# A change to a kernel

A Trainium2 kernel in Tile for eight cores. Each change is traced through the code before it is run; then its result is given, and at the end why.

## The inputs

From the reference program:

~~~python
kernel_name = 'mk_audio_tower_d1_tok_audfeat256_r4_5776eb'
~~~

The reference program's inputs, by name, type and shape, before any split over the cores:

~~~text
x: bfloat16 [8, 750, 64]
L0_tok_w_real: bfloat16 [64, 64, 16]
L0_tok_w_imag: bfloat16 [64, 64, 16]
L0_tok_phases: bfloat16 [16]
L0_attn_W_ih_0: bfloat16 [256, 64]
L0_attn_W_hh_0: bfloat16 [256, 256]
L0_attn_b_ih_0: bfloat16 [256]
L0_attn_b_hh_0: bfloat16 [256]
L0_attn_W_ih_1: bfloat16 [256, 256]
L0_attn_W_hh_1: bfloat16 [256, 256]
L0_attn_b_ih_1: bfloat16 [256]
L0_attn_b_hh_1: bfloat16 [256]
L0_attn_fc_w: bfloat16 [64, 256]
L0_attn_fc_b: bfloat16 [64]
L0_ffn_w1s: bfloat16 [255, 64]
L0_ffn_b1s: bfloat16 [255]
L0_ffn_w2s: bfloat16 [255, 64, 64]
L0_ffn_b2s: bfloat16 [255, 64]
~~~

## The kernel

This version passes the check below.

~~~python
import itertools
import concourse.bass as bass
import concourse.tile as tile
from concourse import mybir
from concourse.masks import make_identity
F32, BF, F16, I32 = mybir.dt.float32, mybir.dt.bfloat16, mybir.dt.float16, mybir.dt.int32
A = mybir.AluOpType
AF = mybir.ActivationFunctionType
AX = mybir.AxisListType
ET = mybir.EngineType
L, C, CP = 12, 62, 63
WARM = 14
TOL = 2.0 ** -9
NT = 6
PIECES = ((0, 2), (2, 4), (4, 5), (5, 6))
def input_shard_spec():
    return {"x": (("core_a", "core_b", "hbm"), None, None)}
def kernel(tc, ins, outs):
    nc = tc.nc
    out = outs[0]
    g = lambda n: ins["L0_" + n][tuple(slice(None) for _ in ins["L0_" + n].shape)]
    x = ins["x"][:, :, :]
    mm = nc.tensor.matmul
    with tc.sbuf_pool(name="const", bufs=1) as cp:
        T = lambda shape, dt, name: cp.tile(shape, dt, name=name)
        idb = T([128, 128], BF, "idb")
        idh = T([128, 128], F16, "idh")
        I2 = T([128, 64], F16, "I2")
        warm = T([128, 512], BF, "warm")
        xx = T([128, 832], BF, "xx")
        xe = T([128, 384], BF, "xe")
        xT = T([128, NT, 132], BF, "xT")
        ph = T([128, 16], BF, "ph")
        off = T([128, 1], F32, "off")
        w2 = T([128, 64, 16], BF, "w2")
        w2r = T([128, 16, 64], BF, "w2r")
        wT = T([128, 8, 128], F16, "wT")
        Wst = T([128, 3, 2, 256], BF, "Wst")
        WT = T([128, 3, 2, 256], BF, "WT")
        U0s = T([128, 2, 64], BF, "U0s")
        U0 = T([66, 256], BF, "U0")
        b1 = T([128, 256], BF, "b1")
        fcs = T([64, 256], BF, "fcs")
        fcT = T([128, 2, 64], BF, "fcT")
        fcb = T([128, 64], BF, "fcb")
        w1s = T([128, 2, 64], BF, "w1s")
        w1T = T([128, 256], BF, "w1T")
        fb1 = T([128, 2], BF, "fb1")
        pb1 = T([128, 2], F32, "pb1")
        nb1 = T([128, 1], F32, "nb1")
        fb2 = T([128, 2, 64], BF, "fb2")
        W2 = [T([128, 8 << e, 64], BF, f"W2_{e}") for e in range(4)]
        W2t = T([128, 8, 64], BF, "W2t")
        ones = T([128, 128], BF, "ones")
        onec = T([128, 1], BF, "onec")
        eps = T([128, 1], F32, "eps")
        Pm = T([128, 256], BF, "Pm")
        Jm = T([128, 127], BF, "Jm")
        Iq = T([128, 2, 256], BF, "Iq")
        Sel = T([128, 2, 23], BF, "Sel")
        cur = [T([128, 2, 64], F16, f"cur{i}") for i in range(2)]
        cur2 = [T([128, 2, 64], F16, f"curb{i}") for i in range(2)]
        h = T([128, NT, 64], F32, "h")
        h2 = T([128, NT, 64], F32, "h2")
        zT = T([66, NT, 128], F16, "zT")
        zT2 = T([66, NT, 128], F16, "zT2")
        H0 = T([128, L, 2, CP], F16, "H0")
        H1 = T([128, 2, NT, 128], F16, "H1")
        Esv = T([128, 2, 2, C], F16, "Esv")
        res = T([128, NT, 64], BF, "res")
        ev = [T([128, 8, (b - a) * 64], BF, f"ev{a}") for a, b in PIECES]
        flag = T([1, 1], I32, "flag")
        mv = T([128, NT, 2], F32, "mv")
        rs = T([128, NT], F32, "rs")
        nm = T([128, NT], F32, "nm")
        z2 = T([128, NT, 64], F32, "z2")
        zz = T([128, NT, 128], F16, "zz")
        zzT = T([128, NT, 128], F16, "zzT")
        ccT = T([128, NT, 128], BF, "ccT")
        ab = T([128, NT, 256], F32, "ab")
        gl = T([128, NT, 256], F32, "gl")
        zd = T([128, NT, 128], F16, "zd")
        PmR = T([128, 9, 128], BF, "PmR")
        GG = T([128, NT, 23], F32, "GG")
        GT = T([128, NT, 2, 128], BF, "GT")
        Ak = [T([128, 9, 128], F16, f"Ak{i}") for i in range(2)]
        Y = [T([128, 23, 64], BF, f"Y{i}") for i in range(2)]
        YU = [T([128, 8, 64], BF, f"YU{i}") for i in range(2)]
        nc.vector.memset(warm[:], 0.0)
        nc.vector.memset(off[0:64], 0.25)
        nc.vector.memset(off[64:128], 0.5)
        nc.vector.memset(xe[:], 0.0)
        nc.vector.memset(xT[:, :, 62:64], 0.0)
        nc.vector.memset(xT[:, :, 126:132], 0.0)
        nc.vector.memset(b1[:], 0.0)
        nc.vector.memset(fcb[:], 0.0)
        nc.vector.memset(fb1[:], 0.0)
        nc.vector.memset(w1s[:, 1, :], 0.0)
        nc.vector.memset(fb2[:, 1, :], 0.0)
        make_identity(nc, idb[:])
        xd = lambda o, dims: bass.AP(tensor=x.tensor, offset=o, ap=dims)
        row = lambda n: g(n).unsqueeze(0)
        load = nc.sync.dma_start
        load(out=ph[:], in_=g("tok_phases").partition_broadcast(128))
        load(out=w2[0:64], in_=g("tok_w_real"))
        load(out=w2[64:128], in_=g("tok_w_imag"))
        for b in range(2):
            load(out=xx[62 * b:62 * b + 62, :], in_=xd(64 * b, [[768, 62], [1, 832]]))
        for b in range(2):
            w = 384 - 64 * b
            load(out=xe[b:b + 1, 0:w], in_=xd((744 + b) * 64, [[w, 1], [1, w]]))
        load(out=U0s[:], in_=g("attn_W_ih_0").rearrange("(m p) k -> p m k", p=128))
        for i, n in enumerate(("W_hh_0", "W_ih_1", "W_hh_1")):
            load(out=Wst[:, i], in_=g("attn_" + n).rearrange("(m p) k -> p m k", p=128))
        load(out=U0[64:65, :], in_=row("attn_b_ih_0"))
        load(out=U0[65:66, :], in_=row("attn_b_hh_0"))
        load(out=b1[0:1, :], in_=row("attn_b_ih_1"))
        load(out=b1[1:2, :], in_=row("attn_b_hh_1"))
        load(out=fcs[:], in_=g("attn_fc_w")[:, :])
        load(out=fcb[0:1, :], in_=row("attn_fc_b"))
        load(out=w1s[:, 0], in_=g("ffn_w1s")[0:128, :])
        load(out=w1s[0:127, 1], in_=g("ffn_w1s")[128:255, :])
        load(out=fb1[:, 0:1], in_=g("ffn_b1s")[0:128].unsqueeze(1))
        load(out=fb1[0:127, 1:2], in_=g("ffn_b1s")[128:255].unsqueeze(1))
        w2s = g("ffn_w2s")
        for hh in range(2):
            pt = slice(64 * hh, 64 * hh + 64)
            for q, a, n in ((0, 0, 1), (1, 1 + hh, 1), (2, 3 + 2 * hh, 2), (4, 7 + 4 * hh, 4)):
                load(out=W2t[pt, q:q + n], in_=w2s[a:a + n].rearrange("f d o -> d f o"))
        load(out=fb2[:, 0], in_=g("ffn_b2s")[0:128, :])
        load(out=fb2[0:127, 1], in_=g("ffn_b2s")[128:255, :])
        for e in range(4):
            n = 2 ** e
            base = 16 * n - 1
            for hh in range(2):
                v = w2s[base + hh * 8 * n:base + (hh + 1) * 8 * n].rearrange("f d o -> d f o")
                load(out=W2[e][hh * 64:hh * 64 + 64], in_=v)
        def constants():
            nc.gpsimd.memset(zT[64:66, :, :], 1.0)
            nc.gpsimd.memset(eps[:], 1e-5)
            nc.gpsimd.memset(ones[:], 1.0)
            nc.gpsimd.memset(H0[:, L - 1, :, 0:1], 0.0)
            nc.gpsimd.memset(H1[:].rearrange("p k i (b c) -> p (k i b) c", b=2)[:, :, 62:64], 0.0)
            nc.gpsimd.memset(onec[:], 1.0)
        def path_constants():
            nc.gpsimd.memset(Iq[:], 0.0)
            for q in range(2):
                nc.gpsimd.tensor_copy(Iq[:, q, 128 * q:128 * q + 128], idb[:])
            nc.gpsimd.memset(Pm[:, 0:1], 0.0)
            nc.gpsimd.memset(Pm[:, 255:256], -1.0)
            nc.gpsimd.tensor_tensor(Jm[:], idb[:, 0:127], idb[:, 127:128].to_broadcast([128, 127]), A.subtract)
            for lv in range(7):
                n = 2 ** lv
                ch = Pm[:, 2 * n - 1:4 * n - 1].rearrange("p (n s) -> p n s", s=2)
                par = Pm[:, n - 1:2 * n - 1]
                nc.gpsimd.tensor_tensor(ch[:, :, 0], par, idb[:, n - 1:2 * n - 1], A.subtract)
                nc.gpsimd.tensor_tensor(ch[:, :, 1], par, Jm[:, n - 1:2 * n - 1], A.add)
            for hh in range(2):
                half = slice(64 * hh, 64 * hh + 64)
                nc.gpsimd.tensor_copy(PmR[:, 0:8, half], Pm[:, 15 + 8 * hh:23 + 8 * hh].unsqueeze(2).to_broadcast([128, 8, 64]))
                nc.gpsimd.tensor_copy(PmR[:, 8:9, half], Pm[:, 1 + hh:2 + hh].unsqueeze(2).to_broadcast([128, 1, 64]))
        def newton_rstd(r, var, pool, w):
            v = pool.tile([128, w], F32, name="nv", tag=f"nw{w}", bufs=3)
            a = pool.tile([128, w], F32, name="na", tag=f"nb{w}", bufs=3)
            yield nc.vector.tensor_scalar(v[:], var, 1e-5, 0.5, A.add, A.mult)
            yield nc.vector.tensor_scalar(r.bitcast(I32), v[:].bitcast(I32), -0.5, 1593272584.0, A.mult, A.add)
            for c in (1.50087896, 1.50000057):
                yield nc.vector.tensor_tensor(a[:], r, r, A.mult)
                yield nc.vector.tensor_tensor(a[:], a[:], v[:], A.mult)
                yield nc.vector.scalar_tensor_tensor(r, a[:], c, r, A.subtract, A.mult)
        with tc.psum_pool(name="pre", bufs=2, reuse_waits="tile") as pre, tc.sbuf_pool(name="sp", bufs=1) as sp:
            ptile = lambda shape, dt, name: pre.tile(shape, dt, name=name, tag="pre", bufs=2)
            slot = lambda j: (j + 1) % NT
            p1 = tc.psum_pool(name="p1", bufs=1, reuse_waits="tile")
            pp = p1.__enter__()
            with tc.manual_schedule(engines={ET.PE, ET.Activation, ET.DVE, ET.Pool}):
                ttile = lambda shape, dt, name: pp.tile(shape, dt, name=name, tag="t", bufs=2)
                pw = [pp.tile([128, 4, 64], F32, name="pw", tag="pw", bufs=2) for _ in range(2)]
                phcs = {}
                pwm = ttile([128, 512], F32, "pwm")
                def dummy(n):
                    for _ in range(n):
                        mm(pwm[:], lhsT=warm[:, 0:128], rhs=warm[:], start=True, stop=True)
                dummy(8)
                INV, MAGIC = 0.15915494309189535, 12582912.0
                u = sp.tile([128, 16], F32, name="u")
                kf = sp.tile([128, 16], F32, name="kf")
                cs = sp.tile([128, 16], F32, name="cs")
                chl = sp.tile([128, 2, 16], F16, name="chl")
                Dg = sp.tile([128, 2, 16, 64], F16, name="Dg")
                nc.vector.tensor_copy(idh[:], idb[:])
                nc.vector.tensor_tensor(I2[:], idb[:, 0:64], idb[:, 64:128], A.add)
                nc.vector.tensor_scalar(u[:], ph[:], INV, off[:], A.mult, A.add)
                nc.vector.tensor_scalar(kf[:], u[:], MAGIC, MAGIC, A.add, A.subtract)
                nc.vector.tensor_sub(u[:], u[:], kf[:])
                nc.scalar.activation(cs[:], u[:], AF.Sin, scale=6.2831850)
                nc.scalar.preload_act_table(AF.Sqrt)
                for q in range(2):
                    nc.scalar.copy(w2r[:, 8 * q:8 * q + 8], w2[:, :, 8 * q:8 * q + 8].rearrange("p c k -> p k c"))
                def diag(eng, hl, q):
                    k = slice(8 * q, 8 * q + 8)
                    eng.tensor_tensor(Dg[:, hl, k], I2[:].unsqueeze(1).to_broadcast([128, 8, 64]),
                                      chl[:, hl, k].unsqueeze(2).to_broadcast([128, 8, 64]), A.mult)
                px = ttile([128, NT, 128], BF, "px")
                for r in range(NT):
                    nc.tensor.transpose(px[:, r, 0:124], xx[0:124, 128 * r:128 * r + 128], idb[0:124, 0:124])
                pe = ptile([128, 3, 128], BF, "pe")
                for r in range(3):
                    nc.tensor.transpose(pe[:, r], xe[:, 128 * r:128 * r + 128], idb[:])
                def xput(copy, r0, r1):
                    copy(xT[:, r0:r1, 0:128].rearrange("p r (b c) -> p r b c", b=2)[:, :, :, 0:62],
                         px[:, r0:r1, 0:124].rearrange("p r (b c) -> p r b c", b=2))
                nc.vector.tensor_copy(chl[:, 0], cs[:])
                nc.vector.tensor_sub(chl[:, 1], cs[:], chl[:, 0])
                diag(nc.gpsimd, 1, 1)
                diag(nc.vector, 0, 0)
                diag(nc.vector, 1, 0)
                diag(nc.vector, 0, 1)
                xput(nc.scalar.copy, 0, 3)
                xput(nc.vector.tensor_copy, 3, 6)
                nc.vector.tensor_copy(xT[:, 0:3, 0:128].rearrange("p r (b c) -> p r b c", b=2)[:, :, :, 62:63],
                                      pe[:, :, 0:2].unsqueeze(3))
                constants()
                def wtrans(i, copy):
                    pwt = ttile([128, 2, 256], BF, "pwt")
                    for k in range(2):
                        for m in range(2):
                            nc.tensor.transpose(pwt[:, k, m * 128:m * 128 + 128], Wst[:, i, m, k * 128:k * 128 + 128], idb[:])
                    copy(WT[:, i], pwt[:])
                for q in range(2):
                    for t in range(2):
                        for m in range(4):
                            k = 8 * q + 2 * m + t
                            for hl in range(2):
                                mm(pw[q][64 * t:64 * t + 64, m], lhsT=w2r[:, k], rhs=Dg[:, hl, k],
                                   start=(m == 0 and hl == 0), stop=(hl == 1), skip_group_check=True)
                    ms = slice(4 * q, 4 * q + 4)
                    nc.scalar.copy(wT[:, ms, 0:64], pw[q][:])
                    nc.vector.tensor_sub(wT[:, ms, 64:128], pw[q][:], wT[:, ms, 0:64])
                pu = ptile([64, 256], BF, "pu")
                for m in range(2):
                    nc.tensor.transpose(pu[:, m * 128:m * 128 + 128], U0s[:, m], idb[:])
                nc.scalar.copy(U0[0:64, :], pu[:])
                wtrans(0, nc.scalar.copy)
                wtrans(1, nc.vector.tensor_copy)
                mv1 = sp.tile([128, NT, 2], F32, name="mv1")
                rs1 = sp.tile([128, NT], F32, name="rs1")
                st1 = sp.tile([128, NT, 6], F32, name="st1")
                xc = sp.tile([128, NT, 64], F32, name="xc")
                z1 = sp.tile([128, NT, 64], F16, name="z1")
                groups = ((0, 1), (1, 2), (2, 3), (3, 4), (4, 6))
                def conv(j, halves=(0, 1)):
                    v = slot(j)
                    a, b = next(x for x in groups if x[0] <= v < x[1])
                    if a not in phcs:
                        pool, tag = (pre, "pre") if a == 4 else (pp, "pw" if a == 1 else "phc")
                        phcs[a] = pool.tile([128, b - a, 64], F32, name="phc", tag=tag, bufs=2)
                    for m in range(4 * halves[0], 4 * halves[-1] + 4):
                        d, r = divmod(j + m, 6)
                        for hl in range(2):
                            mm(phcs[a][:, v - a], lhsT=xT[:, r, d:d + 128], rhs=wT[:, m, 64 * hl:64 * hl + 64],
                               start=(m == 0 and hl == 0 and v == a), stop=(m == 7 and hl == 1), skip_group_check=True)
                def bn(a, b):
                    for v in range(a, b):
                        yield nc.vector.bn_stats(out=st1[:, v], in_=phcs[a][:, v - a])
                    for v in range(a, b):
                        yield nc.vector.bn_aggr(out=mv1[:, v], in_=st1[:, v])
                def center(a, b):
                    yield nc.vector.tensor_tensor(xc[:, a:b], phcs[a][:], mv1[:, a:b, 0:1].to_broadcast([128, b - a, 64]), A.subtract)
                def scale(a, b):
                    yield nc.vector.tensor_tensor(z1[:, a:b], xc[:, a:b], rs1[:, a:b].unsqueeze(2).to_broadcast([128, b - a, 64]), A.mult)
                def keep(a, b):
                    nc.vector.tensor_copy(h[:, a:b], phcs[a][:])
                def zput(a, b):
                    pz = ptile([64, 3, 128], F16, "pz")
                    for v in range(a, b):
                        nc.tensor.transpose(pz[:, v - a], z1[:, v], idh[:])
                    nc.vector.tensor_copy(zT[0:64, a:b, :], pz[:, 0:b - a])
                def newton(mvj, r, eng):
                    v = sp.tile([128, 1], F32, name="nv", tag="nv1", bufs=3)
                    a = sp.tile([128, 1], F32, name="na", tag="na1", bufs=3)
                    yield eng.tensor_scalar(v[:], mvj[:, 1:2], 1e-5, 0.5, A.add, A.mult)
                    yield eng.tensor_scalar(r.bitcast(I32), v[:].bitcast(I32), -0.5, 1593272584.0, A.mult, A.add)
                    for c in (1.50087896, 1.50000057):
                        yield eng.tensor_scalar(a[:], v[:], r, r, A.mult, A.mult)
                        yield eng.tensor_scalar(r, a[:], c, r, A.subtract, A.mult)
                def run(*gens):
                    gens = list(gens)
                    while gens:
                        gens = [x for x in gens if next(x, None) is not None]
                conv(5)
                wtrans(2, nc.scalar.copy)
                run(bn(0, 1))
                nc.scalar.activation(rs1[:, 0:1], mv1[:, 0, 1:2], AF.Sqrt, bias=eps[:])
                nc.scalar.preload_act_table(AF.Gelu)
                run(center(0, 1))
                conv(0)
                b1s = bn(1, 2)
                next(b1s)
                keep(0, 1)
                next(b1s)
                nc.vector.reciprocal(rs1[:, 0:1], rs1[:, 0:1])
                n1 = newton_rstd(rs1[:, 1:2], mv1[:, 1, 1:2], sp, 1)
                next(n1)
                run(scale(0, 1))
                conv(1)
                run(itertools.islice(n1, 3), bn(2, 3))
                run(newton(mv1[:, 2], rs1[:, 2:3], nc.gpsimd))
                path_constants()
                conv(2)
                zput(0, 1)
                n3 = itertools.chain(bn(3, 4), newton_rstd(rs1[:, 3:4], mv1[:, 3, 1:2], sp, 1))
                run(n1, itertools.chain(center(1, 2), itertools.islice(n3, 2), center(2, 3)))
                run(scale(1, 2))
                keep(1, 2)
                run(itertools.islice(n3, 2))
                conv(3)
            def late_weights():
                pf = ptile([128, 2, 64], BF, "pf")
                for k in range(2):
                    nc.tensor.transpose(pf[:, k], fcs[:, k * 128:k * 128 + 128], idb[0:64, 0:64])
                nc.vector.tensor_copy(fcT[:], pf[:])
                p1 = ptile([64, 256], BF, "p1t")
                for m in range(2):
                    nc.tensor.transpose(p1[:, m * 128:m * 128 + 128], w1s[:, m], idb[:])
                nc.vector.tensor_copy(w1T[0:64, :], p1[:])
                nc.vector.tensor_copy(w1T[64:128, :], p1[:])
                nc.vector.memset(nb1[:], -3.0e38)
                nc.vector.tensor_copy(pb1[:], fb1[:])
                nc.vector.tensor_scalar(nb1[0:127], fb1[0:127, 0:1], -1.0, None, A.mult)
                for q in range(2):
                    for b, a, w in ((1, 1, 1), (2, 3, 2), (4, 7, 4)):
                        nc.vector.tensor_tensor(Sel[:, q, b:b + w], Iq[:, q, a:a + w], Iq[:, q, a + w:a + 2 * w], A.add)
                    nc.vector.tensor_copy(Sel[:, q, 0:1], Iq[:, q, 0:1])
                    for e in range(4):
                        w = 2 ** e
                        with nc.allow_low_precision("sums of zeros and a one"):
                            nc.vector.tensor_reduce(Sel[:, q, 7 + w:7 + 2 * w], Iq[:, q, 16 * w - 1:32 * w - 1].rearrange("p (m q) -> p q m", q=w),
                                                    AX.X, A.add)
            def zv(l):
                return zT[:, slot(l // 2), 64 * (l % 2):64 * (l % 2) + C]
            def h1(l, k=slice(None)):
                if l < 0:
                    return H1[:, k, NT - 1, 63:63 + C]
                return H1[:, k, l // 2, 64 * (l % 2):64 * (l % 2) + C]
            def h0(l, k):
                return H0[:, l, k, 1:1 + C] if l >= 0 else H0[:, L - 1, k, 0:C]
            class Steps:
                def __init__(self, pool):
                    self.pool, self.p0, self.p1 = pool, {}, {}
                def u0(self, i, l, last=False):
                    ps = self.p0[i] = self.pool.tile([128, 2, C], F32, name="ps0", tag="t", bufs=2)
                    for m in range(2):
                        mm(ps[:, m], lhsT=U0[:, m * 128:m * 128 + 128], rhs=zv(l), start=(m == 0), stop=(last and m == 1), skip_group_check=True)
                def hh0(self, i, l):
                    for k in range(2):
                        for m in range(2):
                            mm(self.p0[i][:, m], lhsT=WT[:, 0, k, m * 128:m * 128 + 128], rhs=h0(l - 1, k), start=False, stop=(k == 1), skip_group_check=True)
                def tanh0(self, i, l):
                    nc.scalar.activation(H0[:, l, :, 1:1 + C], self.p0.pop(i)[:], AF.Tanh)
                def b1(self, i):
                    ps = self.p1[i] = self.pool.tile([128, 2, C], F32, name="ps1", tag="pw", bufs=2)
                    for m in range(2):
                        mm(ps[:, m], lhsT=b1[:, m * 128:m * 128 + 128], rhs=ones[:, 0:C], start=(m == 0), stop=False, skip_group_check=True)
                def ih1(self, i, l, last=False):
                    for k in range(2):
                        for m in range(2):
                            mm(self.p1[i][:, m], lhsT=WT[:, 1, k, m * 128:m * 128 + 128], rhs=h0(l, k), start=False, stop=(last and k == 1), skip_group_check=True)
                def hh1(self, i, l):
                    for k in range(2):
                        for m in range(2):
                            mm(self.p1[i][:, m], lhsT=WT[:, 2, k, m * 128:m * 128 + 128], rhs=h1(l - 1, k), start=False, stop=(k == 1), skip_group_check=True)
                def tanh1(self, i, l):
                    nc.scalar.activation(h1(l), self.p1.pop(i)[:], AF.Tanh)
            def fc(j):
                po = ptile([128, 64], F32, "po")
                for k in range(2):
                    mm(po[:], lhsT=H1[:, k, j], rhs=fcT[:, k], start=(k == 0), stop=False)
                mm(po[:], lhsT=ones[:], rhs=fcb[:], start=False, stop=True)
                yield nc.vector.tensor_add(h2[:, j], h[:, slot(j)], po[:])
                st = sp.tile([128, 6], F32, name="bnst", tag="bnst", bufs=6)
                yield nc.vector.bn_stats(out=st[:], in_=h2[:, j])
                yield nc.vector.bn_aggr(out=mv[:, j], in_=st[:])
            def normal(j):
                for dst in (zz[:, j, 0:64], z2[:, j]):
                    yield nc.vector.tensor_scalar(dst, h2[:, j], mv[:, j, 0:1], rs[:, j:j + 1], A.subtract, A.mult)
                yield low(j) or True
            def fc_pool(j):
                run(fc(j))
                fc_pool_rest(j)
            def touch(pool, weights):
                pw = pool.tile([1, 8], F32, name="touch", tag="phc", bufs=2)
                for w in weights:
                    mm(pw[:], lhsT=onec[:], rhs=w[:, 0:8, 0], start=True, stop=True)
            def fc_pool_rest(j):
                run(newton(mv[:, j], rs[:, j:j + 1], nc.gpsimd))
                shift(j, nc.gpsimd)
            def shift(j, eng):
                eng.tensor_scalar(nm[:, j:j + 1], mv[:, j, 0:1], rs[:, j:j + 1], -1.0, A.mult, A.mult)
            def normal_act(j):
                for dst in (zz[:, j, 0:64], z2[:, j]):
                    nc.scalar.activation(dst, h2[:, j], AF.Identity, bias=nm[:, j:j + 1], scale=rs[:, j:j + 1])
            def low(j):
                nc.vector.tensor_sub(zz[:, j, 64:128], z2[:, j], zz[:, j, 0:64])
            def ztr(j, eng=nc.scalar.copy):
                pz = ptile([128, 128], F16, "pz2")
                nc.tensor.transpose(pz[:], zz[:, j], idh[:])
                eng(zzT[:, j], pz[:])
                for hh in range(2):
                    eng(zd[64 * hh:64 * hh + 64, j], pz[0:64])
            def score(j):
                pS = ptile([128, 2, 128], F32, "pS")
                for q in range(2):
                    mm(pS[:, q], lhsT=w1T[:, 128 * q:128 * q + 128], rhs=zzT[:, j], start=(q == 0), stop=(q == 1), skip_group_check=True)
                nc.vector.tensor_scalar(ccT[:, j], pS[:, 0], nb1[:], None, A.is_gt)
                return pS
            def magnitude(j, pS, q):
                nc.scalar.activation(ab[:, j, 128 * q:128 * q + 128], pS[:, q], AF.Abs, bias=pb1[:, q:q + 1])
            def gelu(j):
                nc.scalar.activation(gl[:, j], ab[:, j], AF.Gelu)
            def scored(j):
                pS = score(j)
                for q in range(2):
                    magnitude(j, pS, q)
                gelu(j)
            def masked(j, a, b, pool, tag="pa"):
                pa = pool.tile([128, 4, 128], F32, name="pa", tag=tag, bufs=2)
                for s in range(a, b):
                    mm(pa[:, s - a], lhsT=PmR[:, s], rhs=ccT[:, j], start=(s == a), stop=(s == b - 1), skip_group_check=True)
                nc.vector.scalar_tensor_tensor(Ak[j % 2][:, a:b], pa[:, 0:b - a], -0.5,
                                               zd[:, j].unsqueeze(1).to_broadcast([128, b - a, 128]), A.is_gt, A.mult)
            def onpath(j):
                pq = ptile([128, 2, 128], F32, "pq")
                for q in range(2):
                    mm(pq[:, q], lhsT=Pm[:, 128 * q:128 * q + 128], rhs=ccT[:, j], start=(q == 0), stop=(q == 1), skip_group_check=True)
                return pq
            def gated(j, pq):
                nc.vector.scalar_tensor_tensor(GT[:, j].rearrange("p q t -> p (q t)"), pq[:].rearrange("p q t -> p (q t)"), -0.5, gl[:, j],
                                               A.is_gt, A.mult)
            def gates(j):
                pgg = ptile([128, 23], F32, "pgg")
                for q in range(2):
                    mm(pgg[:], lhsT=GT[:, j, q], rhs=Sel[:, q], start=(q == 0), stop=(q == 1))
                nc.scalar.copy(GG[:, j], pgg[:])
            def ysum(j, py):
                for q in range(2):
                    mm(py[:, j], lhsT=GT[:, j, q], rhs=fb2[:, q], start=(j == 0 and q == 0), stop=False, skip_group_check=True)
                for src, n in ((YU[j % 2], 4 if j < NT - 1 else 8), (Y[j % 2][:, 15:23], 0 if j < NT - 1 else 8)):
                    for q in range(n):
                        mm(py[:, j], lhsT=idb[:], rhs=src[:, q], start=False, stop=False, skip_group_check=True)
                nc.vector.tensor_add(res[:, j], h2[:, j], py[:, j])
            class Experts:
                def __init__(self, j, pool, fill):
                    self.j, self.pool, self.fill, self.pt = j, pool, fill, None
                def bank(self):
                    return self.pool.tile([128, 8, 64], F32, name="pt", tag="pt", bufs=3)
                def slip(self, k):
                    for fn in self.fill.get(k, ()):
                        fn()
                def gate(self, pt, q0, w):
                    j = self.j
                    nc.vector.tensor_tensor(Y[j % 2][:, q0:q0 + w], pt[:, 0:w], GG[:, j, q0:q0 + w].unsqueeze(2).to_broadcast([128, w, 64]), A.mult)
                def upper(self):
                    Yj, Uj, Aj = Y[self.j % 2], YU[self.j % 2], Ak[self.j % 2]
                    pt = self.bank()
                    mm(pt[:], lhsT=Aj[:, 8], rhs=W2t[:], start=True, stop=True)
                    self.slip(0)
                    top, pt = pt, self.bank()
                    for s in range(8):
                        for e in range(3):
                            n = 1 << e
                            mm(pt[:, n - 1:2 * n - 1], lhsT=Aj[:, s], rhs=W2[e][:, s * n:(s + 1) * n],
                               start=(s == 0 and e == 0), stop=(s == 7), skip_group_check=True)
                        if s % 2:
                            self.slip(1 + s // 2)
                        if s == (1 if self.j else 3):
                            self.gate(top, 0, 8)
                    self.gate(pt, 8, 7)
                    nc.gpsimd.tensor_tensor(Uj[:, 0:7], Yj[:, 0:7], Yj[:, 8:15], A.add)
                    nc.gpsimd.tensor_copy(Uj[:, 7:8], Yj[:, 7:8])
                def leaves(self, a, b):
                    Yj, Uj, Aj = Y[self.j % 2], YU[self.j % 2], Ak[self.j % 2]
                    if self.pt is None:
                        self.pt = self.bank()
                    for s in range(a, b):
                        mm(self.pt[:], lhsT=Aj[:, s], rhs=W2[3][:, s * 8:(s + 1) * 8], start=(s == 0), stop=(s == 7), skip_group_check=True)
                        if s < 7:
                            self.slip(5 + s)
                    if b == 8:
                        self.gate(self.pt, 15, 8)
                        if self.j < NT - 1:
                            nc.gpsimd.tensor_tensor(Uj[:], Uj[:], Yj[:, 15:23], A.add)
                            nc.gpsimd.tensor_tensor(Uj[:, 0:4], Uj[:, 0:4], Uj[:, 4:8], A.add)
                        self.slip(12)
            with tc.manual_schedule(engines={ET.PE, ET.Activation, ET.DVE, ET.Pool}):
                n = L + WARM
                ls = [(-WARM + i) % L for i in range(n)]
                st = Steps(pp)
                st.u0(0, ls[0], last=True)
                for i in range(n + 1):
                    if i < n:
                        l = ls[i]
                        if i > 0:
                            st.hh0(i, l)
                        st.tanh0(i, l)
                        if l == L - 1 and WARM - L <= i < n - 1:
                            nc.vector.tensor_copy(Esv[:, 0], H0[:, L - 1, :, 1:1 + C])
                    if i > 0:
                        l = ls[i - 1]
                        st.ih1(i - 1, l, last=(i == 1))
                        if i == WARM + 3:
                            run(fc(0))
                            run(newton(mv[:, 0], rs[:, 0:1], nc.vector))
                            run(normal(0))
                        if i > 1:
                            st.hh1(i - 1, l)
                        st.tanh1(i - 1, l)
                        if l == L - 1 and WARM - L <= i - 1 < n - 1:
                            nc.vector.tensor_copy(Esv[:, 1], h1(L - 1))
                    if i == 0:
                        conv(4)
                        zput(1, 2)
                        n4 = itertools.chain(bn(4, 6), newton_rstd(rs1[:, 4:6], mv1[:, 4:6, 1], sp, 2))
                        run(itertools.islice(n3, 3), itertools.islice(n4, 2))
                        run(scale(2, 3))
                        run(n3, itertools.islice(n4, 2), center(3, 4))
                        run(itertools.islice(n4, 1))
                    if i == 2:
                        zput(2, 3)
                        run(scale(3, 4))
                        run(itertools.islice(n4, 3), center(4, 6))
                        keep(2, 3)
                    if i == 4:
                        zput(3, 4)
                        run(n4)
                        run(scale(4, 6))
                        keep(3, 4)
                        keep(4, 6)
                    if i == 6:
                        zput(4, 6)
                    if i + 1 < n:
                        st.u0(i + 1, ls[i + 1])
                    if i < n:
                        st.b1(i)
                    if i == 8:
                        late_weights()
                    k = i - (WARM + 3)
                    if k == 2:
                        run(fc(1))
                        n1 = newton_rstd(rs[:, 1:2], mv[:, 1, 1:2], sp, 1)
                    if k == 5:
                        ztr(0, nc.vector.tensor_copy)
                        run(itertools.islice(n1, 3))
                    if k == 6:
                        pS = score(0)
                        run(itertools.islice(n1, 3))
                        f2 = fc(2)
                        run(itertools.islice(f2, 1))
                    if k == 7:
                        magnitude(0, pS, 0)
                        masked(0, 8, 9, pp, "phc")
                        run(n1, f2)
                        fc_pool_rest(2)
                        masked(0, 0, 4, pp, "phc")
                        shift(1, nc.vector)
                    if k == 8:
                        magnitude(0, pS, 1)
                        gelu(0)
                        masked(0, 4, 8, pp, "phc")
                    if i in (10, 15):
                        touch(pp, (W2t,) if i == 10 else W2[0:2])
                pq = onpath(0)
                gated(0, pq)
                normal_act(1)
                low(1)
                D = sp.tile([128, 2, 2, C], F32, name="D")
                dm = sp.tile([128, 1], F32, name="dm")
                di = sp.tile([128, 1], BF, name="di")
                ends = (H0[:, L - 1, :, 1:1 + C], h1(L - 1))
                nc.vector.tensor_sub(D[:, 0], ends[0], Esv[:, 0])
                nc.vector.tensor_sub(D[:, 1], ends[1], Esv[:, 1])
                def spread():
                    nc.vector.tensor_reduce(dm[:], D[:].rearrange("p a b c -> p (a b c)"), AX.X, A.max, apply_absolute_value=True)
                    nc.vector.tensor_scalar(di[:], dm[:], TOL, None, A.is_gt)
                def verdict():
                    pd = ptile([1, 1], F32, "pd")
                    mm(pd[:], lhsT=di[:], rhs=onec[:], start=True, stop=True)
                    nc.vector.tensor_copy(flag[:], pd[:])
                p1.__exit__(None, None, None)
                with tc.psum_pool(name="p4", bufs=1, reuse_waits="tile") as pp:
                    py = pp.tile([128, NT, 64], F32, name="py")
                    def filling(j):
                        f = {k: [] for k in range(13)}
                        add = lambda k, fn, *args: f[k].append(lambda: fn(*args))
                        if j + 1 < NT:
                            add(1, scored, j + 1)
                            add(3, masked, j + 1, 8, 9, pp)
                            add(3, masked, j + 1, 0, 4, pp)
                            f[4].append(lambda: gated(j + 1, onpath(j + 1)))
                            add(6, masked, j + 1, 4, 8, pp)
                            add(8, gates, j + 1)
                        if j + 2 < NT:
                            add(7, normal_act, j + 2)
                            add(8, low, j + 2)
                            add(11, ztr, j + 2)
                        if j + 3 < NT:
                            add(9, fc_pool, j + 3)
                        if j > 0:
                            add(10, ysum, j - 1, py)
                        return f
                    def first(again=False):
                        f = {k: [] for k in range(13)}
                        add = lambda k, fn, *args: f[k].append(lambda: fn(*args))
                        add(2, gates, 0)
                        add(2, ztr, 1)
                        add(3, scored, 1)
                        if not again:
                            add(4, spread)
                        add(5, masked, 1, 8, 9, pp)
                        add(5, masked, 1, 0, 4, pp)
                        f[6].append(lambda: gated(1, onpath(1)))
                        add(7, normal_act, 2)
                        if not again:
                            add(7, verdict)
                        add(8, low, 2)
                        add(11, fc_pool, 3)
                        add(11, masked, 1, 4, 8, pp)
                        add(12, gates, 1)
                        add(12, ztr, 2)
                        t = Experts(0, pp, f)
                        t.upper()
                        return t
                    t0 = first()
                    t0.leaves(0, 6)
                    bad = nc.values_load(flag[:], min_val=0, max_val=128)
                    with tc.If(bad > 0):
                        nc.vector.tensor_copy(cur[0][:, :, 1:63], H0[:, L - 1, :, 0:C])
                        nc.vector.tensor_copy(cur[1][:, :, 1:63], h1(-1))
                        nc.vector.tensor_copy(zT2[:, 0:5], zT[:, 1:6])
                        nc.vector.tensor_copy(zT2[:, 5:6], zT[:, 0:1])
                        with tc.For_i(0, C, 1):
                            with tc.For_i(0, L, 1) as l:
                                ps = [ptile([128, 2, C], F32, f"ps{i}") for i in range(2)]
                                zl = zT2[:].rearrange("p i t -> p (i t)")[:, bass.ds(l * 64, C)]
                                for i in range(2):
                                    for m in range(2):
                                        mw = slice(m * 128, m * 128 + 128)
                                        if i == 0:
                                            mm(ps[0][:, m], lhsT=U0[:, mw], rhs=zl, start=(m == 0), stop=False, skip_group_check=True)
                                        else:
                                            mm(ps[1][:, m], lhsT=b1[:, mw], rhs=ones[:, 0:C], start=(m == 0), stop=False, skip_group_check=True)
                                        for w, r in (((0, 0),), ((1, 0), (2, 1)))[i]:
                                            for k in range(2):
                                                mm(ps[i][:, m], lhsT=WT[:, w, k, mw], rhs=cur[r][:, k, 1:63], start=False,
                                                   stop=(k == 1 and w != 1), skip_group_check=True)
                                    nc.scalar.activation(cur[i][:, :, 1:63], ps[i][:], AF.Tanh)
                                nc.vector.tensor_copy(H1[:].rearrange("p k i t -> p k (i t)")[:, :, bass.ds(l * 64, C)], cur[1][:, :, 1:63])
                            for i in range(2):
                                nc.vector.tensor_copy(cur2[i][:, :, 1:62], cur[i][:, :, 1:62])
                                nc.vector.tensor_copy(cur[i][:, :, 2:63], cur2[i][:, :, 1:62])
                                nc.vector.memset(cur[i][:, :, 1:2], 0.0)
                        for j in range(2):
                            run(fc(j))
                            run(newton(mv[:, j], rs[:, j:j + 1], nc.vector))
                            run(normal(j))
                        ztr(0)
                        fc_pool(2)
                        scored(0)
                        masked(0, 8, 9, pp)
                        masked(0, 0, 4, pp)
                        masked(0, 4, 8, pp)
                        gated(0, onpath(0))
                        first(True)
                        t0.leaves(0, 6)
                    t0.leaves(6, 8)
                    for j in range(1, NT):
                        t = Experts(j, pp, filling(j))
                        t.upper()
                        t.leaves(0, 8)
                    ysum(NT - 1, py)
            with tc.collective(replica_groups=[list(range(8))], shared_outs=[e[:] for e in ev], sems=len(PIECES)) as c:
                for i, (a, b) in enumerate(PIECES):
                    inc = c.remote_dma_broadcast_einops(ev[i][:], res[:, a:b].rearrange("p j o -> p (j o)"), remote_sem=c.sems[i],
                                                        repeat="R p f -> S p R f")
                    c.wait_inc(c.sems[i], inc, acquire=[ev[i][:]])
            for i, (a, b) in enumerate(PIECES):
                for j in range(a, b):
                    for bb in range(2):
                        w = C if 2 * j + bb < 3 else C - 1
                        dst = bass.AP(tensor=out[:, :, :].tensor, offset=(2 * j + bb) * 64, ap=[[768, w], [735 * 64, 8], [1, 64]])
                        eng = nc.scalar if i == len(PIECES) - 1 and bb else nc.sync
                        eng.dma_start(out=dst, in_=ev[i][64 * bb:64 * bb + w, :, 64 * (j - a):64 * (j - a) + 64])
~~~

## The check

Each version is built for the chip and then run in the instruction-level simulator with its race detector on. The run must end, and the outputs must be finite and agree with the reference within bounds. A version can fail by a data race, a semaphore race, a deadlock, NaN or inf, wrong values, a read of memory that it has not written, or a refusal by the build. The simulator fills memory that was never written with NaN and refuses most reads of bytes that still belong to an earlier tile. Tile gives a tile its slot at its first write; tiles of one tag take their slots in the order in which the code first writes them, while other ready work may be reordered; a deadlock over slots is found when the kernel is built.

## Change 1, to the kernel above

~~~diff
--- before.py
+++ after.py
@@ -201,15 +201,12 @@
                     k = slice(8 * q, 8 * q + 8)
                     eng.tensor_tensor(Dg[:, hl, k], I2[:].unsqueeze(1).to_broadcast([128, 8, 64]),
                                       chl[:, hl, k].unsqueeze(2).to_broadcast([128, 8, 64]), A.mult)
-                px = ttile([128, NT, 128], BF, "px")
+                px = [ttile([128, 3, 128], BF, "px") for _ in range(2)]
                 for r in range(NT):
-                    nc.tensor.transpose(px[:, r, 0:124], xx[0:124, 128 * r:128 * r + 128], idb[0:124, 0:124])
-                pe = ptile([128, 3, 128], BF, "pe")
-                for r in range(3):
-                    nc.tensor.transpose(pe[:, r], xe[:, 128 * r:128 * r + 128], idb[:])
+                    nc.tensor.transpose(px[r // 3][:, r % 3, 0:124], xx[0:124, 128 * r:128 * r + 128], idb[0:124, 0:124])
                 def xput(copy, r0, r1):
                     copy(xT[:, r0:r1, 0:128].rearrange("p r (b c) -> p r b c", b=2)[:, :, :, 0:62],
-                         px[:, r0:r1, 0:124].rearrange("p r (b c) -> p r b c", b=2))
+                         px[r0 // 3][:, :, 0:124].rearrange("p r (b c) -> p r b c", b=2))
                 nc.vector.tensor_copy(chl[:, 0], cs[:])
                 nc.vector.tensor_sub(chl[:, 1], cs[:], chl[:, 0])
                 diag(nc.gpsimd, 1, 1)
@@ -218,8 +215,6 @@
                 diag(nc.vector, 0, 1)
                 xput(nc.scalar.copy, 0, 3)
                 xput(nc.vector.tensor_copy, 3, 6)
-                nc.vector.tensor_copy(xT[:, 0:3, 0:128].rearrange("p r (b c) -> p r b c", b=2)[:, :, :, 62:63],
-                                      pe[:, :, 0:2].unsqueeze(3))
                 constants()
                 def wtrans(i, copy):
                     pwt = ttile([128, 2, 256], BF, "pwt")
@@ -234,6 +229,12 @@
                             for hl in range(2):
                                 mm(pw[q][64 * t:64 * t + 64, m], lhsT=w2r[:, k], rhs=Dg[:, hl, k],
                                    start=(m == 0 and hl == 0), stop=(hl == 1), skip_group_check=True)
+                    if q == 0:
+                        pe = ptile([128, 3, 128], BF, "pe")
+                        for r in range(3):
+                            nc.tensor.transpose(pe[:, r], xe[:, 128 * r:128 * r + 128], idb[:])
+                        nc.vector.tensor_copy(xT[:, 0:3, 0:128].rearrange("p r (b c) -> p r b c", b=2)[:, :, :, 62:63],
+                                              pe[:, :, 0:2].unsqueeze(3))
                     ms = slice(4 * q, 4 * q + 4)
                     nc.scalar.copy(wT[:, ms, 0:64], pw[q][:])
                     nc.vector.tensor_sub(wT[:, ms, 64:128], pw[q][:], wT[:, ms, 0:64])
@@ -248,18 +249,16 @@
                 st1 = sp.tile([128, NT, 6], F32, name="st1")
                 xc = sp.tile([128, NT, 64], F32, name="xc")
                 z1 = sp.tile([128, NT, 64], F16, name="z1")
-                groups = ((0, 1), (1, 2), (2, 3), (3, 4), (4, 6))
-                def conv(j, halves=(0, 1)):
+                def conv(j, p0=0, p1=16):
                     v = slot(j)
-                    a, b = next(x for x in groups if x[0] <= v < x[1])
-                    if a not in phcs:
-                        pool, tag = (pre, "pre") if a == 4 else (pp, "pw" if a == 1 else "phc")
-                        phcs[a] = pool.tile([128, b - a, 64], F32, name="phc", tag=tag, bufs=2)
-                    for m in range(4 * halves[0], 4 * halves[-1] + 4):
+                    if v not in phcs:
+                        pool, tag = (pre, "pre") if v == 4 else (pp, "pw" if v == 1 else "phc")
+                        phcs[v] = pool.tile([128, 1, 64], F32, name="phc", tag=tag, bufs=2)
+                    for p in range(p0, p1):
+                        hl, m = divmod(p, 8)
                         d, r = divmod(j + m, 6)
-                        for hl in range(2):
-                            mm(phcs[a][:, v - a], lhsT=xT[:, r, d:d + 128], rhs=wT[:, m, 64 * hl:64 * hl + 64],
-                               start=(m == 0 and hl == 0 and v == a), stop=(m == 7 and hl == 1), skip_group_check=True)
+                        mm(phcs[v][:, 0], lhsT=xT[:, r, d:d + 128], rhs=wT[:, m, 64 * hl:64 * hl + 64],
+                           start=(p == 0), stop=(p == 15), skip_group_check=True)
                 def bn(a, b):
                     for v in range(a, b):
                         yield nc.vector.bn_stats(out=st1[:, v], in_=phcs[a][:, v - a])
@@ -482,6 +481,16 @@
                     Yj, Uj, Aj = Y[self.j % 2], YU[self.j % 2], Ak[self.j % 2]
                     if self.pt is None:
                         self.pt = self.bank()
+                    if self.j == NT - 1:
+                        for e0, e1 in ((0, 6), (6, 8)):
+                            pt = self.pt if e0 == 0 else self.bank()
+                            for s in range(8):
+                                mm(pt[:, 0:e1 - e0], lhsT=Aj[:, s], rhs=W2[3][:, s * 8 + e0:s * 8 + e1], start=(s == 0), stop=(s == 7),
+                                   skip_group_check=True)
+                                if e0 == 0:
+                                    self.slip(5 + s)
+                            self.gate(pt, 15 + e0, e1 - e0)
+                        return
                     for s in range(a, b):
                         mm(self.pt[:], lhsT=Aj[:, s], rhs=W2[3][:, s * 8:(s + 1) * 8], start=(s == 0), stop=(s == 7), skip_group_check=True)
                         if s < 7:
@@ -518,26 +527,35 @@
                         if l == L - 1 and WARM - L <= i - 1 < n - 1:
                             nc.vector.tensor_copy(Esv[:, 1], h1(L - 1))
                     if i == 0:
-                        conv(4)
                         zput(1, 2)
-                        n4 = itertools.chain(bn(4, 6), newton_rstd(rs1[:, 4:6], mv1[:, 4:6, 1], sp, 2))
-                        run(itertools.islice(n3, 3), itertools.islice(n4, 2))
+                        n4 = itertools.chain(bn(4, 5), newton_rstd(rs1[:, 4:5], mv1[:, 4, 1:2], sp, 1))
+                        run(itertools.islice(n3, 3), itertools.islice(n4, 3))
                         run(scale(2, 3))
-                        run(n3, itertools.islice(n4, 2), center(3, 4))
-                        run(itertools.islice(n4, 1))
+                        keep(2, 3)
+                        run(n3, itertools.islice(n4, 3), center(3, 4))
+                    if i == 1:
+                        conv(4, 0, 6)
                     if i == 2:
                         zput(2, 3)
-                        run(scale(3, 4))
-                        run(itertools.islice(n4, 3), center(4, 6))
-                        keep(2, 3)
+                        conv(4, 6, 12)
+                        run(scale(3, 4), n4, center(4, 5))
+                        run(scale(4, 5))
+                        n5 = itertools.chain(bn(5, 6), newton_rstd(rs1[:, 5:6], mv1[:, 5, 1:2], sp, 1))
+                    if i == 3:
+                        conv(4, 12, 16)
                     if i == 4:
                         zput(3, 4)
-                        run(n4)
-                        run(scale(4, 6))
+                        run(itertools.islice(n5, 2))
+                        run(itertools.islice(n5, 4), center(5, 6))
                         keep(3, 4)
-                        keep(4, 6)
                     if i == 6:
-                        zput(4, 6)
+                        zput(4, 5)
+                        run(n5)
+                        run(scale(5, 6))
+                        keep(4, 5)
+                        keep(5, 6)
+                    if i == 8:
+                        zput(5, 6)
                     if i + 1 < n:
                         st.u0(i + 1, ls[i + 1])
                     if i < n:
~~~

### Trace

1. The hunks, in the diff's order.
   - `px` becomes two `[128, 3, 128]` BF tiles, tag "t"; the `pe` transposes are removed here; `xput` indexes `px[r0 // 3]`.
   - The copy from `pe` into `xT` column 62 is removed from before `constants()`.
   - The `pe` tile (tag "pre"), its transposes and its copy return inside the `q` loop at `q == 0`, after the `pw[0]` matmuls.
   - `conv` takes a range `p0..p1` of 16 products, high halves first; each `v` has its own PSUM tile: v = 4 in "pre", 1 in "pw", the rest in "phc".
   - `leaves` for `j == NT - 1` is split into experts 0 to 5 and 6 to 7, in two "pt" banks.
   - The RNN loop re-times `conv(4)`, `bn`, `center`, `scale`, `keep` and `zput` for slices 2 to 5; `n4` and `n5` replace the two-wide newton.

2. Do the two `px` tiles upset tag "t" (bufs 2)? The first writes come in the order `pwm`, `px[0]`, `px[1]`, `pwt`. `px[1]` takes the bank of `pwm`, whose only accesses are the eight dummy matmuls on PE; the Trainium skill's TensorE page says MATMULs start and complete in program order, and Tile adds the release. `wtrans(0)` then needs `px[0]` or `px[1]` read. Those reads are `xput(nc.scalar.copy, 0, 3)` and `xput(nc.vector.tensor_copy, 3, 6)`, both issued before any reader that needs `pwt`. Transposes r = 0, 2, 3, 5 go to (0,0), (0,2), (1,0), (1,2). `xput` with r0 = 3 reads `px[1][:, :, 0:124]`, three slices, into `xT[:, 3:6]`. Shapes agree, and each tile is 768 bytes, inside a bank.

3. Can the moved `pe` copy close a cycle on DVE, or arrive after a reader? It sits on DVE after the three vector `diag` calls and before `tensor_sub(wT...)`. Its transposes follow the `q = 0` matmuls, which read `Dg[:, 0:2, 0:8]`, written by `diag(nc.vector, 0, 0)` and `diag(nc.vector, 1, 0)` earlier on DVE. So it waits only for earlier work. The first reader of column 62 of `xT` is `conv(5)`, which comes after both `q` trips. The earlier memset of columns 62:64 also precedes it. In "pre", `pe` is still first and `pu` second. Closed.

4. Does the new `conv` cover all products once? For j = 5: p = 0 gives hl 0, m 0, divmod(5, 6) = (0, 5); p = 7 gives m 7, (2, 0); p = 8 gives hl 1, m 0; p = 15 ends. `d + 128` is at most 130, within 132. `start` is only at p = 0 and `stop` at 15. For j = 4, v = 5, the pieces 0..6, 6..12, 12..16 tile 0..16 exactly. Other matmuls run between the pieces: could their `start=True` clear the bits of that sum? The skill's PSUM page limits the clear to the bank written and its quadrants. The other tiles are in other banks, as every PSUM tile is padded to a bank, so the partial sum survives.

5. Tag "phc" (bufs 2): first writes v = 0, 2, 3, 5. v = 3 needs v = 0, released by `keep(0, 1)`, issued before `conv(2)`. v = 5 begins at i = 1 and needs v = 2 or 3. The readers of v = 2 are `bn(2, 3)`, `center(2, 3)` and `keep(2, 3)`, the last now on DVE at i = 0. DVE work at i = 0 waits for the `zput(1, 2)` transposes and `conv(3)`, all earlier on PE. No loop. v = 3 goes at `keep(3, 4)` (i = 4), v = 5 at `keep(5, 6)` (i = 6), ahead of `touch` at i = 10.

6. Tag "pre" (bufs 2): v = 4 is written by `conv(3)` and now lives until `keep(4, 5)` at i = 6, after the pz of `zput(1, 2)`, `(2, 3)`, `(3, 4)` and `(4, 5)`. Do these need its slot? Each pz is read by its own DVE copy at once, so one slot serves them in turn, taken from the free pool. The earlier code similarly held its v = 4 tile past `zput(3, 4)`. `late_weights` and `zput(5, 6)` at i = 8 come after `keep(4, 5)`. No slot wait points forward.

7. Generator counts. `newton_rstd` yields 2 + 2·3 = 8, so `n3`, `n4`, `n5` have 10 each.
   - `n3`: 2 + 2 before the loop, 3 at i = 0, then the last 3 at i = 0; `scale(3, 4)` at i = 2 follows, with `center(3, 4)` already issued.
   - `n4`: 3 + 3 at i = 0, the last 4 at i = 2 beside `center(4, 5)`; `scale(4, 5)` follows in its own `run`.
   - `n5` is made at i = 2 but lazily; `bn(5, 6)` first reads `phcs[5]` at i = 4, after p = 15 at i = 3. It takes 2 + 4, then `run(n5)` takes 4 at i = 6, then `scale(5, 6)`.
   `rs1` and `mv1` slices are written before every use. Tags "nw1" and "nb1" have 3 buffers: when `n5` starts, `n1` is finished, so its slot is free.

8. Is `zT` ready for `u0`? `u0(i + 1)` is issued at the end of trip i. With l = (i - 14) mod 12: i = 2 reads slot 1, i = 4 slot 2, i = 6 slot 3, i = 8 slot 4, i = 10 slot 5. The `zput` calls are at trips 0, 2, 4, 6 and 8, and the `u0` calls at 1, 3, 5, 7 and 9. Each write is one trip ahead, and Tile orders it. `z1[5]` from i = 6 is ready for `zput(5, 6)` at i = 8. `h[1..5]` and `h[0]` are all kept before `fc(0)` at i = 17.

9. The last `leaves`: pt `[:, 0:6]` takes `W2[3][:, s*8 : s*8+6]`, and the second bank takes `s*8+6 : s*8+8`; output widths 384 and 128. Gates write `Y` columns 15..20 and 21..22, so 15:23 is complete for `ysum(5)`, which sums `YU[1]` 0..7 and `Y[1][:, 15:23]`. Slips 5 to 12 run in the first pass, so `ysum(4)` at 10 is still called. The `return` skips the two j < 5 adds and slip 12, already run. "pt" has 3 buffers; the fourth `bank()` takes the slot of `top`, gated in `upper`. That closes it too.

10. The riskiest new access is the split accumulation of `phcs[5]`, in a reused "phc" slot. It is closed by `keep(2, 3)` at i = 0 for the slot and by `conv(4, 12, 16)` at i = 3, ahead of `bn(5, 6)` at i = 4. No fault was met, so the forecast is that the version passes.

Verdict before the run: it passes the check (chance of passing: 91 in 100).

### Result

The version passed the check.

## Why change 1 passed

A near version read memory that it had not written, or went out of bounds:

~~~text
concourse.bass_interp.WorkerFailure: Worker process crashed during simulation: 1 (exit code 1), 2 (exit code 1), 3 (exit code 1), 4 (exit code 1), 5 (exit code 1), 6 (exit code 1), 7 (exit code 1), 8 (exit code 1)
Worker 1 raised RuntimeError: Attempt to read data for sbuf tensor mv1_340 (id: 85) accessed memory that's uninitialized
(The other workers' errors are in this exception's `raised`, and on stderr.)
~~~

From that version to this one:

~~~diff
--- before.py
+++ after.py
@@ -546,5 +546,6 @@
                     if i == 4:
                         zput(3, 4)
-                        run(itertools.islice(n5, 6), center(5, 6))
+                        run(itertools.islice(n5, 2))
+                        run(itertools.islice(n5, 4), center(5, 6))
                         keep(3, 4)
                     if i == 6:
~~~

Slice 5 could most easily have broken at i == 4, where its mean is computed and then subtracted. `run` takes one item from each generator per round, and issue order is also program order for Tile's dependencies. `center(5, 6)` reads `mv1[:, 5, 0:1]`, and only the second item of `n5`, `bn_aggr`, writes that slice.

The near version had `run(itertools.islice(n5, 6), center(5, 6))`. Its first round issues `bn_stats`, then the subtraction. At that point nothing has written `mv1[:, 5]`, so there is no producer to wait for. `bn_aggr` comes only in round two. The message, uninitialized `mv1_340`, fits this read. It names the tensor but not the reader; the subtraction is the only read of `mv1[:, 5]` that the near version issues before `bn_aggr`.

This version runs `run(itertools.islice(n5, 2))` first, so `bn_stats` and `bn_aggr` precede `center`. The remaining `islice(n5, 4)` keeps the total at 6, and `run(n5)` at i == 6 takes the last 4 of 10. The deciding rule comes from the code's `run`, and the memory check from the message. At i == 2, `center(4, 5)` is safe because `n4` had issued its first two items at i == 0.

On a chip. No chip run of this version is shown, and a pass in the simulator leaves that open.

The trace in hindsight. The forecast was right. Step 7 came nearest to deciding it: it counted "2 + 4" and stated "`rs1` and `mv1` slices are written before every use", but did not unroll the rounds of `run`, so the order of `bn_aggr` against `center(5, 6)` was asserted. Step 10 ranked `phcs[5]` riskiest; the near run failed at `mv1`.

Step 5 is loose, not false, in "needs v = 2 or 3": any free slot of the tag would serve, but v = 3 is still held until `keep(3, 4)` at i == 4, so at i == 1 only the slot of v = 2 can serve. `keep(2, 3)` at i == 0 closes it, as the step says. The recounts in the other steps hold. The pass settles the slot doubts of steps 5, 6 and 9.

To carry over. When a change interleaves a generator that ends its statistics with one that reads them, unroll the round-robin rounds and check that the aggregating instruction is issued before the first reader. A correct total of items per trip does not show that order.
